# A change to a kernel

A Trainium2 kernel in raw Bass. Each change is traced through the code before it is run; then its result is given, and at the end why.

## The inputs

From the reference program:

~~~python
kernel_name = 'mk_prb_d1_jaxref_r8_dca872'
_drawn_inputs = setup_inputs
def setup_inputs(seed: int=0):
    np.random.seed(seed)
    _w = jnp.asarray
    def _L0_attn_setup():
        import jax, jax.numpy as jnp
        import numpy as np
        EMB = 128
        HEADS = 16
        HEAD_SIZE = EMB // HEADS
        B, T = (2, 256)
        key = jax.random.key(seed)
        k1, k2, k3 = jax.random.split(key, 3)
        x = jax.random.normal(k1, (B, T, EMB), dtype=jnp.float32)
        w_qkv = jax.random.normal(k2, (EMB, 3 * EMB), dtype=jnp.float32) * EMB ** (-0.5)
        w_proj = jax.random.normal(k3, (EMB, EMB), dtype=jnp.float32) * EMB ** (-0.5)
        b_proj = jnp.zeros((EMB,), dtype=jnp.float32)
        return {'x': x, 'w_qkv': w_qkv, 'w_proj': w_proj, 'b_proj': b_proj}
    _L0_attn_in = _L0_attn_setup()
    def _L0_ffn_setup():
        import jax, jax.numpy as jnp
        import numpy as np
        HIDDEN = 128
        INTER = 512
        N_EXPERTS = 8
        TOP_K = 2
        INIT_STD = 0.02
        key = jax.random.key(seed)
        ks = jax.random.split(key, 6)
        x = jax.random.normal(ks[0], (2, 128, HIDDEN), dtype=jnp.float32)
        Wg = jax.random.normal(ks[1], (N_EXPERTS, HIDDEN), dtype=jnp.float32) * INIT_STD
        W1 = jax.random.normal(ks[2], (N_EXPERTS, HIDDEN, INTER), dtype=jnp.float32) * INIT_STD
        b1 = jnp.zeros((N_EXPERTS, INTER), dtype=jnp.float32)
        W2 = jax.random.normal(ks[3], (N_EXPERTS, INTER, HIDDEN), dtype=jnp.float32) * INIT_STD
        b2 = jnp.zeros((N_EXPERTS, HIDDEN), dtype=jnp.float32)
        return {'x': x, 'Wg': Wg, 'W1': W1, 'b1': b1, 'W2': W2, 'b2': b2}
    _L0_ffn_in = _L0_ffn_setup()
    _d = {'L0_attn_x': _L0_attn_in['x'], 'L0_attn_w_qkv': _L0_attn_in['w_qkv'], 'L0_attn_w_proj': _L0_attn_in['w_proj'], 'L0_attn_b_proj': _L0_attn_in['b_proj'], 'L0_ffn_Wg': _L0_ffn_in['Wg'], 'L0_ffn_W1': _L0_ffn_in['W1'], 'L0_ffn_b1': _L0_ffn_in['b1'], 'L0_ffn_W2': _L0_ffn_in['W2'], 'L0_ffn_b2': _L0_ffn_in['b2']}
    _x0 = _d['L0_attn_x']
    _d['L0_attn_x'] = jax.random.normal(jax.random.fold_in(jax.random.key(seed), 1), (4, 1024, 128), dtype=_x0.dtype)
    del _x0
    return _d
def setup_inputs(seed=0):
    import zlib
    import numpy as np
    out = dict(_drawn_inputs(seed))
    spreads = {'L0_attn_b_proj': (0.0, 0.1), 'L0_ffn_b1': (0.0, 0.483), 'L0_ffn_b2': (0.0, 0.1)}
    factors = {}
    for name, (base, spread) in spreads.items():
        noise = np.random.default_rng([zlib.crc32(name.encode()), seed]).standard_normal(out[name].shape)
        drawn = base * np.exp(spread * noise) if base else spread * noise
        out[name] = jnp.asarray(drawn.astype(out[name].dtype))
    for name, factor in factors.items():
        out[name] = (out[name] * factor).astype(out[name].dtype)
    return out
~~~

## The kernel

This version passes the check below. Parts that the changes do not touch are left out, as marked.

~~~python
from contextlib import ExitStack
import concourse.bass as bass
import numpy as np
from concourse import mybir
F32 = mybir.dt.float32
F32R = mybir.dt.float32r
I32 = mybir.dt.int32
ACT = mybir.ActivationFunctionType
ALU = mybir.AluOpType
AX = mybir.AxisListType
B, T, C = 4, 1024, 128
TOK = B * T
P = 128
NT = TOK // P
TPB = T // P
H, D = 16, 8
HG = 4
G4 = H // HG
UNITS = B * G4
E, I = 8, 512
CH = I // P
W = 512
# ... lines 23 to 25 left out
MASKED = -1.0e30
BK = 256
# ... lines 28 to 35 stand in the diff
K_ID, K_MASK, K_U, K_ONE = 0, P, 2 * P, 3 * P
K_RANK = 4 * P
# ... lines 38 to 44 stand in the diff
DIAG = [s for s, (c, j, q, n) in enumerate(SUB) if q == P * j]
MAXES = [(i, 0, P * (i + 1), True, 0) for i in range(4)] + \
# ... lines 47 to 58 stand in the diff
    parts += [("relay", n) for n in range(2)] + [("clear",), ("fetch",), ("relay", 2)]
    parts += [("norm", 1), ("xt", 2), ("stats", 2), ("xt", 3), ("vg", 0), ("norm", 2), ("stats", 3), ("xt", 4), ("vg", 1),
# ... lines 61 to 70 left out
    parts = []
# ... lines 72 to 74 left out
def unit_parts(n):
    parts, f, nf = [], GROUP_OF.get(n), GROUP_OF.get(n + 1)
# ... lines 77 to 80 left out
    def take(count):
        group, todo[:] = todo[:count], todo[count:]
        return group
# ... lines 84 to 89 left out
    def late_values():
        if n > 0:
            parts.extend([("values", n - 1, NS - 1), ("evacuate", n - 1, 1)])
    if n >= 1 and n + 2 < UNITS:
        parts.append(("relay", n + 2))
# ... lines 95 to 108 stand in the diff
        if n == 0:
            count = 8 if s < 4 else 6
        group = take(count)
        if not any(x[0] in full_array for x in parts[here:]):
# ... lines 113 to 120 left out
        if s == 0 and n > 0:
            parts.append(("rows", n, 1))
        if s == 3 and n == 0:
            parts.append(("rows", 0, 1))
        if s == 7 and n + 1 < UNITS:
# ... lines 126 to 135 stand in the diff
            parts.append(("columns", n // G4 - 1, 1))
        if s == 6:
            parts.append(("turn", n, 0))
# ... lines 139 to 148 left out
        if nf is not None and s == 7:
            parts.append(("load_rows", nf))
            if nf == 0:
                parts.extend([("reload",), ("load_up", 0), ("load_down", 0)])
        if nf is not None and s in (10, 11):
            parts.append(("rows_in", nf, s - 10))
        if n < 2:
# ... lines 156 to 166 stand in the diff
    return parts
def schedule():
    parts = setup_parts()
    for n in range(UNITS):
        parts += unit_parts(n)
# ... lines 172 to 178 stand in the diff
         "project": "D", "rows_in": "D", "down": "D"}
AUX = [x for x in SCHED if x[0] in FREES]
AUXI = {x: i for i, x in enumerate(AUX)}
NEXT_AUX = {x: next((y for y in SCHED[i:] if y[0] in FREES), None) for i, x in enumerate(SCHED) if x[0] == "warm"}
WARM = 3
D_AFTER = {x: sum(FREES[y[0]] == "D" for y in AUX[:i + 1]) for i, x in enumerate(AUX)}
A_AFTER = {x: sum(FREES[y[0]] == "A" for y in AUX[:i + 1]) for i, x in enumerate(AUX)}
PAIRS = [x for x in SCHED if x[0] in ("scores", "hidden")]
PAIRI = {x: i for i, x in enumerate(PAIRS)}
# ... lines 188 to 202 left out
def wait(eng, sem, value):
    if value > 0:
        eng.wait_ge(sem, value)
def bcast(ap, n):
    return ap.unsqueeze(len(ap.shape)).to_broadcast([*ap.shape, n])
def mid(ap, n):
    return ap.unsqueeze(1).to_broadcast([ap.shape[0], n, ap.shape[1]])
def layer_kernel(nc, x, w_qkv, w_proj, b_proj, Wg, W1, b1, W2, b2, consts, out):
    ctx = ExitStack()
    with ctx:
        def sb(name, shape, dt=F32):
            return ctx.enter_context(nc.sbuf_tensor(name, shape, dt))
        def sem(name):
            return ctx.enter_context(nc.semaphore(name))
        cst = sb("cst", [P, CONSTS])
        ident, cmask = cst[:, K_ID:K_ID + P], cst[:, K_MASK:K_MASK + P]
# ... lines 219 to 238 stand in the diff
        mneg, mT = sb("mneg", [P, HG, D, 4]), sb("mT", [P, P])
        junk = sb("junk", [P, 3, P])
        ot, rden = sb("ot", [P, 2, W]), sb("rden", [P, 4, HG])
        attn, attnT = sb("attn", [P, TPB, G4, HG, D]), sb("attnT", [P, T])
        hid = sb("hid", [P, GB, CH, BK])
# ... lines 244 to 255 stand in the diff
        tmp = probs[:, :, :, :].rearrange("p a b w -> p (a b w)")
        def gtile(i):
            return tmp[:, i * NT * E:(i + 1) * NT * E].rearrange("p (t e) -> p t e", e=E)
        logits, eq, first1, rest, first2, slotv, ebc = (gtile(i) for i in range(7))
        scan = [tmp[:, 2048 + 512 * i:2048 + 8 * 52 + 512 * i].rearrange("p (t e) -> p t e", e=E) for i in range(2)]
        tmp2 = tmp[:, 3072:4096]
        top1, top2, c1, c2, dlt, ex, den, pos = (tmp2[:, 32 * i:32 * i + 32] for i in range(8))
        cnt8, cnts, nb, cumex, cuminc, basep = (tmp2[:, 256 + 16 * i:256 + 16 * i + 8] for i in range(6))
# ... lines 264 to 278 stand in the diff
        c_loaded, s_loaded, w_loaded = sem("c_loaded"), sem("s_loaded"), sem("w_loaded")
        w1_loaded, p_loaded, b_stored, xs_zero = sem("w1_loaded"), sem("p_loaded"), sem("b_stored"), sem("xs_zero")
        chain, small_zero, smallT_ready, smallT_done = sem("chain"), sem("small_zero"), sem("smallT_ready"), sem("smallT_done")
        pchain, mv_ready, rstd_ready, xn_ready = sem("pchain"), sem("mv_ready"), sem("rstd_ready"), sem("xn_ready")
        wall_ready, wh_done, wl_done = sem("wall_ready"), sem("wh_done"), sem("wl_done")
        w1h_done, w1l_done, w1_stored = sem("w1h_done"), sem("w1l_done"), sem("w1_stored")
        zeroed = sem("zeroed")
        cnt_ready, dlt_ready, ex_ready, slots_ready = sem("cnt_ready"), sem("dlt_ready"), sem("ex_ready"), sem("slots_ready")
        scattered, reloaded, based, gathered = sem("scattered"), [sem(f"reloaded{b}") for b in range(B)], sem("based"), [sem(f"gathered{b}") for b in range(B)]
        relayed = [sem(f"relayed{i}") for i in range(3)]
        aux_ready, aux_d, aux_a, high_done = sem("aux_ready"), sem("aux_d"), sem("aux_a"), sem("high_done")
        sc_ready, sc_done, sel_done, pv_done, ot_evac = sem("sc_ready"), sem("sc_done"), sem("sel_done"), sem("pv_done"), sem("ot_evac")
        mrow_done, negh_done, mneg_ready = sem("mrow_done"), sem("negh_done"), sem("mneg_ready")
# ... lines 292 to 298 stand in the diff
            return aux[AUXI[part] % 3]
        def pair(part):
            return sc[PAIRI[part] % 2]
        @block.sync
        def _(sp):
            for b in range(B):
                sp.dma_start(xn[:, TPB * b:TPB * b + TPB, :], x_v[:, b]).then_inc(x_loaded[b], 16)
                if b == 0:
                    sp.dma_start(wall[:, 0:C], w_qkv[:, C:2 * C]).then_inc(w_loaded, 16)
                    sp.dma_start(wall[:, C:2 * C], w_qkv[:, 0:C]).then_inc(w_loaded, 16)
                    sp.dma_start(wall[:, 2 * C:3 * C], w_qkv[:, 2 * C:3 * C]).then_inc(w_loaded, 16)
# ... lines 310 to 312 left out
            sp.dma_start(b_scr[:, :, 0:CH].rearrange("e p c -> p e c"),
                         b1T.rearrange("p (e c) -> p e c", c=CH)).then_inc(b_stored, 16)
            sp.dma_start(b_scr[:, :, CH:CH + C], b2.unsqueeze(1).to_broadcast([E, P, C])).then_inc(b_stored, 16)
            experts = {}
            for part in SCHED:
                what = part[0]
                if what == "relay":
                    n = part[1]
                    i, rows = n % 3, slice(32 * (n % G4), 32 * (n % G4) + 32)
                    if n < 3:
                        sp.wait_ge(zeroed, 9)
                    else:
                        sp.wait_ge(sc_ready, both(PAIRI, n - 3, NS - 1))
                    if n % G4 == 0:
                        sp.wait_ge(aux_d, D_AFTER["qk", n // G4, 1, 1])
                    for r in range(3):
                        sp.dma_start(kT[i][r:P:4, :].bitcast(F32), (kqh, kql, kqh)[r][rows, 0, :].bitcast(F32)) \
                            .then_inc(relayed[i], 16)
                        sp.dma_start(qT[i][r:P:4, :].bitcast(F32), (kqh, kqh, kql)[r][rows, 1, :].bitcast(F32)) \
                            .then_inc(relayed[i], 16)
                    sp.dma_start(qT[i][3:P:4, :].bitcast(F32), mid(zero[0:32, :], T // P)).then_inc(relayed[i], 16)
# ... lines 334 to 341 stand in the diff
                    sp.dma_start(qT[n % 3][3:P:4, W * c:W * c + W].bitcast(F32), mT[:, :].bitcast(F32)) \
                        .then_inc(rows_set[c], 16)
# ... lines 344 to 348 left out
                elif what == "reload":
                    sp.wait_ge(scattered, 16 * TOPK * NT)
                    for b in range(B):
# ... lines 352 to 396 stand in the diff
                        sp.wait_ge(comb2_done, b + 1)
                    else:
                        sp.wait_ge(aux_d, D_AFTER["project", b, 1])
                    sp.dma_start(out_v[:, b], res[:, TPB * b:TPB * b + TPB, :]).then_inc(stored, 16)
            sp.wait_ge(stored, 16 * B)
        @block.gpsimd
# ... lines 403 to 412 stand in the diff
                    i = part[1]
                    t = slice(TPB * i, TPB * i + TPB)
# ... lines 415 to 432 left out
                elif what == "scatter":
                    t, k = part[1:]
# ... lines 435 to 444 stand in the diff
                    block_ = probs[:, s % 2, 2 * half:2 * half + 2, 0:P]
                    nc.gpsimd.affine_select(out=block_, in_=block_, compare_op=ALU.is_ge, fill=0.0, base=0,
                                            pattern=[[0, 2], [1, P]], channel_multiplier=-1).then_inc(sel_done, 1)
                elif what == "load_up":
                    f = part[1]
                    if f <= B:
                        b = f - 1
                        if b >= 0:
                            pool.wait_ge(reloaded[b], 16)
                            if b == 0:
                                pool.wait_ge(p_loaded, 32)
# ... lines 456 to 471 stand in the diff
            act.wait_ge(small_zero, 1)
            act.dma_start(small[0:32, :], b1.rearrange("e (c p) -> (e c) p", p=P)).then_inc(s_loaded, 16)
            act.dma_start(small[64:72, :], Wg).then_inc(s_loaded, 16)
            for part in SCHED:
# ... lines 476 to 479 left out
                elif what == "xt":
                    r = part[1]
                    act.wait_ge(aux_ready, AUXI[part] + 1)
                    nc.scalar.copy(xh[:, W * r:W * r + W], bank(part)[:, :]).then_inc(high_done, 1)
                elif what == "qk":
                    b, j, c = part[1:]
                    act.wait_ge(aux_ready, AUXI[part] + 1)
# ... lines 487 to 489 left out
                elif what == "vg":
                    tiles = VG_TILES[part[1]]
# ... lines 492 to 509 left out
                elif what == "rows":
                    act.wait_ge(aux_ready, AUXI[part] + 1)
                    i = ROWS[part]
                    for c in range(2):
                        before = sum(1 for x, k in ROWS.items() if k < i and x[2] == c)
                        wait(act, rows_set[c], 16 * before)
                    nc.scalar.copy(mT[:, :].bitcast(F32R), bank(part)[:, 0:P]).then_inc(aux_a, 1)
                elif what == "scores":
                    n, s, half = part[1:]
                    cols = SUB[s][3]
                    if (n, s) == (0, 0):
                        act.wait_ge(slots_ready, 1)
                    act.wait_ge(sc_ready, PAIRI[part] + 1)
                    if s >= 2:
                        act.wait_ge(pv_done, VALS["values", n, s - 2] + 1)
                    elif n > 0:
                        act.wait_ge(pv_done, VALS["values", n - 1, NS - 2 + s] + 1)
                    nc.scalar.activation(probs[:, s % 2, 2 * half:2 * half + 2, 0:cols], pair(part)[:, :, 0:cols],
                                         ACT.Exp).then_inc(sc_done, 1)
# ... lines 529 to 543 stand in the diff
                    act.wait_ge(pv_done, VALS["values", n, 3 if c == 0 else NS - 1] + 1)
                    if ("turn", n - 1, c) in TURNS:
                        act.wait_ge(aux_ready, AUXI["turn", n - 1, c] + 1)
# ... lines 547 to 557 stand in the diff
                    act.wait_ge(aux_ready, AUXI[part] + 1)
                    nc.scalar.copy(attnT[:, W * c:W * c + W], bank(part)[:, :]).then_inc(aux_a, 1)
        @block.tensor
        def _(pe):
            def aux_free(part):
                i = AUXI[part] - 3
                if i >= 0:
                    if FREES[AUX[i][0]] == "D":
                        pe.wait_ge(aux_d, D_AFTER[AUX[i]])
# ... lines 567 to 579 left out
            for part in SCHED:
# ... lines 581 to 583 left out
                if what == "xt":
                    r = part[1]
                    pe.wait_ge(xn_ready, r + 1)
                    for t in range(4):
                        last_ = nc.tensor.transpose(bank(part)[:, P * t:P * t + P], xn[:, 4 * r + t, :], ident)
# ... lines 589 to 597 left out
                elif what == "vg":
                    for i, t in enumerate(VG_TILES[part[1]]):
# ... lines 600 to 603 left out
                        last_ = split_tokens(dst, tok)
# ... lines 605 to 633 left out
                elif what == "values":
                    n, s = part[1:]
                    c, j, q, cols = SUB[s]
# ... lines 637 to 642 left out
                    for h in range(HG):
                        at = H * VD * (TPB * (n // G4) + j) + VD * (HG * (n % G4) + h)
                        last_ = nc.tensor.matmul(ov[32 * h:32 * h + 32, W - cols:W], v[:, at:at + 32],
# ... lines 646 to 654 left out
                elif what == "turn":
                    n, c = part[1:]
                    pe.wait_ge(ot_evac, EVAC["evacuate", n, c] + 1)
                    for t in range(4):
                        last_ = nc.tensor.transpose(bank(part)[:, P * t:P * t + P], ot[:, c, P * t:P * t + P], ident)
                    last_.then_inc(aux_ready, 1)
                elif what == "columns":
                    b, c = part[1:]
                    pe.wait_ge(aux_d, D_AFTER["turn", G4 * b + G4 - 1, c])
                    for t in range(4):
                        last_ = nc.tensor.transpose(bank(part)[:, P * t:P * t + P],
                                                    attn[:, 4 * c + t].rearrange("p g h d -> p (g h d)"), ident)
                    last_.then_inc(aux_ready, 1)
                elif what == "project":
                    b, c = part[1:]
                    pe.wait_ge(aux_a, A_AFTER["columns", b, c])
                    if PROJ[part] == 0:
                        pe.wait_ge(p_loaded, 32)
                    for t in range(4):
                        tok = slice(W * c + P * t, W * c + P * t + P)
                        last_ = nc.tensor.matmul(bank(part)[:, P * t:P * t + P], attnT[:, tok], wp[:, :],
                                                 start=True, stop=True)
                    last_.then_inc(aux_ready, 1)
# ... lines 678 to 704 stand in the diff
            links = [0]
            def link(ins):
# ... lines 707 to 715 left out
            def top_two():
# ... lines 717 to 726 left out
                nc.vector.reduce_sum(cnt8, sel.rearrange("p t e -> p e t"), axis=AX.X).then_inc(cnt_ready, 1)
            def slots():
                dve.wait_ge(aux_d, D_AFTER["prefix",])
# ... lines 730 to 737 left out
                for i, d in enumerate((1, 2, 4, 8, 16)):
                    src, dst = scan[i % 2], scan[1 - i % 2]
                    link(nc.vector.tensor_tensor(dst[:, 16:16 + NT, :], src[:, 16:16 + NT, :],
                                                 src[:, 16 - d:16 - d + NT, :], ALU.add))
                link(nc.vector.tensor_tensor(slotv, scan[1][:, 16:16 + NT, :], mid(basep, NT), ALU.add))
                for k, first in enumerate((first1, first2)):
# ... lines 744 to 750 stand in the diff
                link(nc.vector.tensor_copy(eb[:, :], ebf))
                dve.wait_ge(ex_ready, 1)
# ... lines 753 to 755 left out
            def low_part(part, dst, high, cols):
                dve.wait_ge(high_done, HIGH[part] + 1)
                nc.vector.tensor_tensor(dst, bank(part)[:, 0:cols], high.bitcast(F32), ALU.subtract).then_inc(aux_d, 1)
            def negated_maxima(n, c):
                i = 2 * n + c
                dve.wait_ge(aux_d, LAST_MAX[n, c])
                wait(dve, aux_ready, AUXI["rows", n, 0] + 1 if c else (AUXI["rows", n - 1, 1] + 1 if n else 0))
                nc.vector.reduce_max(mrow[:, :, :], maxes[:, 4 * c:4 * c + 4].rearrange("p t s h -> p t h s"),
                                     axis=AX.X).then_inc(mrow_done, 1)
# ... lines 765 to 772 left out
            for part in SCHED:
                what = part[0]
                if what == "stats":
                    i = part[1]
                    dve.wait_ge(x_loaded[i], 16)
                    for t in range(TPB * i, TPB * i + TPB):
                        last_ = nc.vector.bn_stats(stats[:, t, :], xn[:, t, :])
                    link(last_)
                    for t in range(TPB * i, TPB * i + TPB):
                        last_ = nc.vector.bn_aggr(meanvar[:, t, :], stats[:, t, :])
# ... lines 783 to 803 left out
                elif what == "qk":
                    b, j, c = part[1:]
                    cols = slice(W * c, W * c + W)
                    low_part(part, kql[:, j, cols], kqh[:, j, cols], W)
                elif what == "max":
                    n, m = part[1:]
                    s, h = divmod(m, HG)
                    i, _, cols, diagonal, slot = MAXES[s]
# ... lines 812 to 830 left out
                elif what == "turn":
                    n, c = part[1:]
                    src = bank(part)[:, :].rearrange("p (t h r) -> p t h r", h=HG, r=32)
                    dve.wait_ge(aux_ready, AUXI[part] + 1)
                    nc.vector.reciprocal(rden[:, :, :], src[:, :, :, D]).then_inc(rden_done, 1)
                    dve.wait_ge(rden_done, TURNS[part] + 1)
                    nc.vector.tensor_tensor(attn[:, 4 * c:4 * c + 4, n % G4], src[:, :, :, 0:D], bcast(rden[:, :, :], D),
                                            ALU.mult).then_inc(aux_d, 1)
                elif what == "project":
                    b, c = part[1:]
                    dve.wait_ge(aux_ready, AUXI[part] + 1)
                    dve.wait_ge(based, 2 * b + c + 1)
                    if b == B - 1:
                        dve.wait_ge(comb2_done, B)
                    dst = res[:, TPB * b + 4 * c:TPB * b + 4 * c + 4, :]
                    nc.vector.tensor_tensor(dst, bank(part)[:, :].rearrange("p (t c) -> p t c", c=C), dst,
# ... lines 847 to 863 stand in the diff
                        dve.wait_ge(based, 2 * B)
                    for k in range(TOPK):
                        if k == 1:
                            dve.wait_ge(comb1_done, b + 1)
                        for t in range(TPB * b, TPB * b + TPB):
                            last_ = nc.vector.scalar_tensor_tensor(out=res[:, t, :], in0=yg[k][:, t, :],
                                                                   scalar=r12[:, k, t:t + 1], in1=res[:, t, :],
                                                                   op0=ALU.mult, op1=ALU.add)
                        last_.then_inc((comb1_done, comb2_done)[k], 1)
_INS = ["L0_attn_x", "L0_attn_w_qkv", "L0_attn_w_proj", "L0_attn_b_proj", "L0_ffn_Wg", "L0_ffn_W1", "L0_ffn_b1",
        "L0_ffn_W2", "L0_ffn_b2"]
def shape_constants():
    c = np.zeros((P, CONSTS), np.float32)
    c[:, K_ID:K_ID + P] = np.eye(P)
    c[:, K_MASK:K_MASK + P] = np.triu(np.full((P, P), MASKED), 1)
    c[:, K_U:K_U + P] = np.triu(np.ones((P, P)), 1)
    c[:, K_ONE:K_ONE + P] = 1
# ... lines 881 to 887 stand in the diff
    from concourse.bass_utils import run_bass_kernel_spmd
    nc = bacc.Bacc("TRN2", target_bir_lowering=False, num_devices=1)
    arrays, args = {}, []
    for name in _INS:
        a = np.ascontiguousarray(inputs[name])
        arrays[f"in_{name}"] = a
        args.append(nc.dram_tensor(f"in_{name}", a.shape, mybir.dt.from_np(a.dtype), kind="ExternalInput").ap())
    arrays["shape_consts"] = shape_constants()
    args.append(nc.dram_tensor("shape_consts", (P, CONSTS), F32, kind="ExternalInput").ap())
    args.append(nc.dram_tensor("out_0", (B, T, C), F32, kind="ExternalOutput").ap())
# ... lines 898 to 900 left out
~~~

## The check

Each version is built for the chip and then run in the instruction-level simulator with its race detector on. The run must end, and the outputs must be finite and agree with the reference within bounds. A version can fail by a data race, a semaphore race, a deadlock, NaN or inf, wrong values, a read of memory that it has not written, or a refusal by the build. The simulator fills memory that was never written with NaN and refuses most reads of bytes that still belong to an earlier tile.

## Change 1, to the kernel above

~~~diff
--- before.py
+++ after.py
@@ -28,8 +28,10 @@
 TOPK = 2
 NBLK = (TOPK * TOK - E) // BK + E
 GB = 4
-NGRP = (NBLK + GB - 1) // GB
 SLOTS = NBLK * BK
+XW = C + 1
+SPARE = 6
+BACK = TOPK * TOK + SPARE * P
 THR = TOK // BK
 VD = D + 1
 VPAD = 32
@@ -38,7 +40,8 @@
 K_THR = K_RANK + E
 K_LOWER = K_THR + THR
 K_BLK = K_LOWER + E * E
-CONSTS = K_BLK + NGRP * GB
+K_DEST = K_BLK + NBLK
+CONSTS = K_DEST + TOPK * NT + SPARE
 SUB = [(0, j, P * j, W - P * j) for j in range(4)] + [(1, j, W, W) for j in range(4)] + \
       [(1, j, P * j, T - P * j) for j in range(4, TPB)]
 NS = len(SUB)
@@ -47,12 +50,24 @@
         [x for i in range(4, TPB) for x in ((i, 0, W, False, 1), (i, W, P * (i + 1) - W, True, 0))]
 NM = HG * len(MAXES)
 HALF_M = HG * 4
-FFN_UNIT = list(range(3, 3 + NGRP))
+FFN_UNIT = list(range(3, UNITS - 1))
 GROUP_OF = {u: f for f, u in enumerate(FFN_UNIT)}
-GATHER_UNIT = FFN_UNIT[-1] + 1
+NGRP = len(FFN_UNIT)
+FIRST = [NBLK * f // NGRP for f in range(NGRP + 1)]
 VG_TILES = [list(range(t, min(t + 3, NT))) for t in range(0, NT, 3)]
 def blocks_of(f):
-    return range(GB * f, min(GB * f + GB, NBLK))
+    return range(FIRST[f], FIRST[f + 1])
+def uses(f, i):
+    return sum(FIRST[g + 1] - FIRST[g] > i for g in range(f + 1))
+def user_before(f, i):
+    for g in range(f - 1, -1, -1):
+        if FIRST[g + 1] - FIRST[g] > i:
+            return g, FIRST[g] + i
+    return None
+def sent(lane, f):
+    return len(range(lane, BK // P * FIRST[f], SPARE))
+def half_of(f, i):
+    return [b for b in blocks_of(f) if (b - FIRST[f]) // 2 == i]
 def setup_parts():
     parts = [("weights",), ("stats", 0), ("stats", 1), ("norm", 0), ("xt", 0), ("xt", 1)]
     parts += [("qk", 0, j, c) for c in range(2) for j in range(2)]
@@ -95,14 +110,15 @@
     if f is not None:
         for b in blocks_of(f):
             parts.append(("hidden", f, b))
-            if b % GB == 1:
+            if b - FIRST[f] == 1:
                 late_values()
-            group = take(3)
+            group = take(12 // len(blocks_of(f)))
             parts.extend(group + after_maxima(group))
         if f + 1 < NGRP:
             parts.append(("load_up", f + 1))
     subs = [(b, u) for b in blocks_of(f) for u in range(BK // P)] if f is not None else []
-    full_array = ("rows_in", "turn", "columns", "project", "qk", "down")
+    full_array = ("rows_in", "turn", "columns", "project", "qk", "down", "hidden")
+    step_of = (2, 3, 4, 5, 7, 8) if len(subs) == 6 else range(2, 2 + len(subs))
     here = 0
     for s in range(NS):
         count = -(-len(todo) // (NS - s))
@@ -126,10 +142,10 @@
             parts.append(("rows", n + 1, 0))
         if s == 1 and n > 0:
             parts.append(("turn", n - 1, 1))
-        if 2 <= s < 2 + len(subs):
-            parts.append(("down", f) + subs[s - 2])
-            if s - 2 in (3, len(subs) - 1):
-                parts.append(("store_rows", f, int(s - 2 > 3)))
+        if subs and s - 1 in step_of:
+            parts.append(("send", f) + subs[step_of.index(s - 1)])
+        if subs and s in step_of:
+            parts.append(("down", f) + subs[step_of.index(s)])
         if s == 4:
             parts.append(("evacuate", n, 0))
         if s == 3 and n % G4 == 0 and n > 0:
@@ -156,11 +172,10 @@
             i = 4 + 30 * n + (5 * s + 1) // 2
             for x in range(i, 4 + 30 * n + (5 * s + 6) // 2):
                 parts.append(("scatter", x, 0))
-        if n >= GATHER_UNIT:
-            i = 2 * ((n - GATHER_UNIT) * NS + s)
-            parts.extend(("gather",) + divmod(x, TOPK) for x in range(i, min(i + 2, TOPK * NT)))
-        if n == UNITS - 1 and s in (0, 3, 6, 10):
-            b = (0, 3, 6, 10).index(s)
+        if n == UNITS - 1 and s == 0:
+            parts.extend(("fetch_back", b) for b in range(B))
+        if n == UNITS - 1 and s in (4, 6, 8, 10):
+            b = (4, 6, 8, 10).index(s)
             parts.append(("combine", b))
             if b < B - 1:
                 parts.append(("store", b))
@@ -172,7 +187,7 @@
     n = UNITS - 1
     parts += [("values", n, NS - 1), ("evacuate", n, 1), ("turn", n, 1),
               ("columns", B - 1, 1), ("project", B - 1, 1), ("store", B - 1)]
-    scatters = iter([(t, k) for t in range(NT) for k in range(TOPK)])
+    scatters = iter([(t, k) for k in range(TOPK) for t in range(NT)])
     return [("scatter",) + next(scatters) if x[0] == "scatter" else x for x in parts]
 SCHED = schedule()
 FREES = {"xt": "D", "qk": "D", "vg": "A", "max": "D", "prefix": "D", "rows": "A", "turn": "D", "columns": "A",
@@ -219,20 +234,23 @@
         upper, ones = cst[:, K_U:K_U + P], cst[:, K_ONE:K_ONE + P]
         rank8, thr = cst[:, K_RANK:K_RANK + E], cst[:, K_THR:K_THR + THR]
         lower8 = cst[:, K_LOWER:K_LOWER + E * E].rearrange("p (a b) -> p a b", b=E)
-        blk_no = cst[0:1, K_BLK:K_BLK + NGRP * GB]
+        blk_no = cst[0:1, K_BLK:K_BLK + NBLK]
+        dest = [cst[:, K_DEST + NT * k:K_DEST + NT * k + NT] for k in range(TOPK)]
+        spare = cst[:, K_DEST + TOPK * NT:K_DEST + TOPK * NT + SPARE]
         wall = sb("wall", [P, 3 * C + E])
         wh, wl = sb("wh", [P, 3 * C + E], F32R), sb("wl", [P, 3 * C + E], F32R)
         wp, bp = sb("wp", [P, C]), sb("bp", [P, C])
         small, smallT = sb("small", [P, P]), sb("smallT", [P, 72])
         b1T, wgT = smallT[:, 0:32], smallT[:, 64:72]
-        xn = sb("xn", [P, NT, C])
+        xrow = sb("xrow", [P, NT, XW])
+        xn = xrow[:, :, 0:C]
         xh, xl = sb("xh", [P, TOK], F32R), sb("xl", [P, TOK], F32R)
         stats = sb("stats", [P, NT, 6])
         meanvar, rstd, veps, half_ = sb("meanvar", [P, NT, 2]), sb("rstd", [P, NT]), sb("veps", [P, NT]), sb("half", [P, E])
         kqh, kql = sb("kqh", [P, 2, T], F32R), sb("kql", [P, 2, T], F32R)
         kT = [sb(f"kT{i}", [P, T], F32R) for i in range(3)]
         qT = [sb(f"qT{i}", [P, T], F32R) for i in range(3)]
-        zero = sb("zero", [P, P])
+        zero = sb("zero", [P, C])
         v = sb("v", [P, NT * H * VD + VPAD])
         probs = sb("probs", [P, 2, HG, W])
         maxes, mrow = sb("maxes", [P, TPB, 3, HG]), sb("mrow", [P, 4, HG])
@@ -244,12 +262,13 @@
         w1b = [sb(f"w1b{i}", [P, 2, I], F32R) for i in range(GB)]
         w2b = [sb(f"w2b{i}", [P, CH, C]) for i in range(GB)]
         bias = [sb(f"bias{i}", [P, CH + C]) for i in range(GB)]
-        xsin = sb("xsin", [P, 2 * GB, C])
+        xsin, back = sb("xsin", [P, 2 * GB, XW]), sb("back", [P, 2, 2 * GB], I32)
         xsh, xsl = sb("xsh", [P, GB * BK], F32R), sb("xsl", [P, GB * BK], F32R)
         ysb = sb("ysb", [P, 2 * GB, C])
         r12 = sb("r12", [P, TOPK, NT])
-        posi, eb = sb("posi", [P, TOPK, NT], I32), sb("eb", [1, NGRP * GB], I32)
+        posi, eb = sb("posi", [P, TOPK, NT], I32), sb("eb", [1, NBLK], I32)
         w1_in = hid[:, :, :, :].rearrange("p a b c -> p (a b c)").rearrange("p (e i) -> p e i", i=I)
+        zrow = ysb[:, :, :].rearrange("p a c -> p (a c)")[:, 0:SPARE * XW].rearrange("p (v c) -> p v c", c=XW)
         res = xn
         yg = [xh[:, :].bitcast(F32).rearrange("p (t c) -> p t c", c=C),
               xl[:, :].bitcast(F32).rearrange("p (t c) -> p t c", c=C)]
@@ -264,15 +283,15 @@
         cnts = tmp2[:, 384:400]
         nbc = tmp2[:, 400:528].rearrange("p (e j) -> p e j", j=THR)
         ctmp = tmp2[:, 528:592].rearrange("p (a b) -> p a b", b=E)
-        ebf = tmp2[0:1, 592:592 + NGRP * GB]
-        ebc = tmp2[0:1, 640:640 + NGRP * GB * E].rearrange("p (b e) -> p b e", e=E)
+        ebf = tmp2[0:1, 592:592 + NBLK]
+        ebc = tmp2[0:1, 640:640 + NBLK * E].rearrange("p (b e) -> p b e", e=E)
         sc = [ctx.enter_context(nc.psum_tensor(f"sc{i}", [P, 2, W], F32)) for i in range(2)]
         aux = [ctx.enter_context(nc.psum_tensor(f"aux{i}", [P, W], F32)) for i in range(3)]
         ov = ctx.enter_context(nc.psum_tensor("ov", [P, W], F32))
         w1_scr = nc.dram_tensor("w1_scr", [E, P, 2 * I], F32, kind="Internal").ap()
         b_scr = nc.dram_tensor("b_scr", [E, P, CH + C], F32, kind="Internal").ap()
-        xs = nc.dram_tensor("xs", [SLOTS, C], F32, kind="Internal").ap()
-        ys = nc.dram_tensor("ys", [SLOTS, C], F32, kind="Internal").ap()
+        xs = nc.dram_tensor("xs", [SLOTS, XW], F32, kind="Internal").ap()
+        ys = nc.dram_tensor("ys", [BACK, C], F32, kind="Internal").ap()
         x_v = x.rearrange("b (t p) c -> p b t c", p=P)
         out_v = out.rearrange("b (t p) c -> p b t c", p=P)
         x_loaded = [sem(f"x_loaded{i}") for i in range(B)]
@@ -292,7 +311,8 @@
         rows_set = [sem(f"rows_set{i}") for i in range(2)]
         rden_done = sem("rden_done")
         rows_loaded, up_loaded = sem("rows_loaded"), [sem(f"up_loaded{i}") for i in range(GB)]
-        down_loaded, ys_stored = [sem(f"down_loaded{i}") for i in range(GB)], [sem(f"ys_stored{i}") for i in range(2)]
+        down_loaded = [sem(f"down_loaded{i}") for i in range(GB)]
+        dest_set, back_ready, returned = sem("dest_set"), sem("back_ready"), [sem(f"returned{i}") for i in range(SPARE)]
         comb1_done, comb2_done, stored = sem("comb1_done"), sem("comb2_done"), sem("stored")
         block = ctx.enter_context(nc.Block())
         def bank(part):
@@ -334,8 +354,10 @@
                 elif what == "fetch":
                     sp.dma_start(w1_in, W1.rearrange("e h i -> h e i")).then_inc(w1_loaded, 16)
                 elif what == "clear":
-                    sp.dma_start(xs.rearrange("(t p) c -> p t c", p=P), mid(zero[:, :], NBLK * BK // P)) \
-                        .then_inc(xs_zero, 16)
+                    sp.wait_ge(dest_set, 2)
+                    tiles = xs.rearrange("(g v p) c -> v p g c", p=P, v=SPARE)
+                    for i in range(SPARE):
+                        sp.dma_start(tiles[i], mid(zrow[:, i, :], SLOTS // P // SPARE)).then_inc(xs_zero, 16)
                 elif what == "rows":
                     n, c = part[1:]
                     sp.wait_ge(aux_a, A_AFTER[part])
@@ -352,45 +374,45 @@
                         sp.dma_start(res[:, TPB * b:TPB * b + TPB, :], x_v[:, b]).then_inc(reloaded[b], 16)
                 elif what == "load_rows":
                     f = part[1]
-                    nb_ = len(blocks_of(f))
                     if f == 0:
                         sp.wait_ge(scattered, 16 * TOPK * NT)
                     else:
                         sp.wait_ge(aux_ready, AUXI["rows_in", f - 1, 1] + 1)
-                    sp.dma_start(xsin[:, 0:2 * nb_, :],
-                                 xs[GB * BK * f:GB * BK * f + BK * nb_].rearrange("(t p) c -> p t c", p=P)) \
+                        sp.wait_ge(back_ready, f)
+                    sp.dma_start(xsin[:, 0:2 * len(blocks_of(f)), :],
+                                 xs[BK * FIRST[f]:BK * FIRST[f + 1]].rearrange("(t p) c -> p t c", p=P)) \
                         .then_inc(rows_loaded, 16)
                 elif what == "load_up":
                     f = part[1]
                     if f == 0:
                         sp.wait_ge(slots_ready, 1)
                         sp.wait_ge(w1_stored, 16 * E)
-                    for b in blocks_of(f):
-                        if b >= GB:
-                            sp.wait_ge(sc_ready, PAIRI["hidden", f - 1, b - GB] + 1)
+                    for i, b in enumerate(blocks_of(f)):
+                        if user_before(f, i):
+                            sp.wait_ge(sc_ready, PAIRI[("hidden",) + user_before(f, i)] + 1)
                         experts[b] = sp.value_load(eb[0:1, b:b + 1], min_val=0, max_val=E - 1)
-                        sp.dma_start(w1b[b % GB][:, :, :].bitcast(F32).rearrange("p a i -> p (a i)"),
+                        sp.dma_start(w1b[i][:, :, :].bitcast(F32).rearrange("p a i -> p (a i)"),
                                      w1_scr[bass.ds(experts[b], 1)].rearrange("o p f -> p (o f)")) \
-                            .then_inc(up_loaded[b % GB], 16)
+                            .then_inc(up_loaded[i], 16)
                 elif what == "load_down":
                     f = part[1]
                     if f == 0:
                         sp.wait_ge(b_stored, 32)
-                    for b in blocks_of(f):
-                        if b >= GB:
-                            sp.wait_ge(aux_d, D_AFTER["down", f - 1, b - GB, 1])
-                        sp.dma_start(w2b[b % GB][:, :, :], W2[bass.ds(experts[b], 1)].rearrange("o (c p) h -> p (o c) h", p=P)) \
-                            .then_inc(down_loaded[b % GB], 16)
-                        sp.dma_start(bias[b % GB][:, :], b_scr[bass.ds(experts[b], 1)].rearrange("o p f -> p (o f)")) \
-                            .then_inc(down_loaded[b % GB], 16)
-                elif what == "store_rows":
-                    f, i = part[1:]
-                    mine = [b for b in blocks_of(f) if b % GB // 2 == i]
-                    nb_ = len(mine)
-                    sp.wait_ge(aux_d, D_AFTER["down", f, mine[-1], 1])
-                    row = GB * BK * f + 2 * BK * i
-                    sp.dma_start(ys[row:row + BK * nb_].rearrange("(t p) c -> p t c", p=P),
-                                 ysb[:, GB * i:GB * i + 2 * nb_, :]).then_inc(ys_stored[i], 16)
+                    for i, b in enumerate(blocks_of(f)):
+                        if user_before(f, i):
+                            sp.wait_ge(aux_d, D_AFTER[("down",) + user_before(f, i) + (1,)])
+                        sp.dma_start(w2b[i][:, :, :], W2[bass.ds(experts[b], 1)].rearrange("o (c p) h -> p (o c) h", p=P)) \
+                            .then_inc(down_loaded[i], 16)
+                        sp.dma_start(bias[i][:, :], b_scr[bass.ds(experts[b], 1)].rearrange("o p f -> p (o f)")) \
+                            .then_inc(down_loaded[i], 16)
+                elif what == "fetch_back":
+                    b = part[1]
+                    for lane in range(SPARE):
+                        sp.wait_ge(returned[lane], 16 * sent(lane, NGRP))
+                    sp.wait_ge(aux_ready, AUXI["qk", B - 1, 1, 1] + 1)
+                    rows = ys[TOPK * T * b:TOPK * T * (b + 1)].rearrange("(t p k) c -> k p t c", p=P, k=TOPK)
+                    for k in range(TOPK):
+                        sp.dma_start(yg[k][:, TPB * b:TPB * b + TPB, :], rows[k]).then_inc(gathered[b], 16)
                 elif what == "store":
                     b = part[1]
                     if b < B - 1:
@@ -403,10 +425,14 @@
         def _(pool):
             nc.gpsimd.memset(small[:, :], 0.0).then_inc(small_zero, 1)
             nc.gpsimd.memset(half_[:, :], -0.5).then_inc(pchain, 1)
+            nc.gpsimd.memset(zrow[:, :, 0:C], 0.0)
             nc.gpsimd.memset(zero[:, :], 0.0).then_inc(zeroed, 1)
             for i in range(3):
                 nc.gpsimd.memset(kT[i][:, :].bitcast(F32), 1.0).then_inc(zeroed, 1)
             chains = 1
+            pool.wait_ge(c_loaded, 16)
+            nc.gpsimd.tensor_copy(zrow[:, :, C], spare).then_inc(dest_set, 1)
+            nc.gpsimd.tensor_copy(xrow[:, :, C], dest[0]).then_inc(dest_set, 1)
             for part in SCHED:
                 what = part[0]
                 if what == "stats":
@@ -435,10 +461,14 @@
                     if (t, k) == (0, 0):
                         pool.wait_ge(slots_ready, 1)
                         pool.wait_ge(xn_ready, 2 * B)
-                        pool.wait_ge(xs_zero, 16)
+                        pool.wait_ge(xs_zero, 16 * SPARE)
+                    if (t, k) == (0, 1):
+                        pool.wait_ge(scattered, 16 * NT)
+                        nc.gpsimd.tensor_copy(xrow[:, :, C], dest[1]).then_inc(dest_set, 1)
+                        pool.wait_ge(dest_set, 3)
                     nc.gpsimd.indirect_dma_start(
                         out=xs[:, :], out_offset=bass.IndirectOffsetOnAxis(ap=posi[:, k, t:t + 1], axis=0),
-                        in_=xn[:, t, :], in_offset=None).then_inc(scattered, 16)
+                        in_=xrow[:, t, :], in_offset=None).then_inc(scattered, 16)
                 elif what == "scores" and part[2] in DIAG:
                     s, half = part[2:]
                     pool.wait_ge(sc_done, PAIRI[part] + 1)
@@ -456,16 +486,21 @@
                             for c in range(2):
                                 dst = res[:, TPB * b + 4 * c:TPB * b + 4 * c + 4, :]
                                 nc.gpsimd.tensor_tensor(dst, dst, mid(bp[:, :], 4), ALU.add).then_inc(based, 1)
-                elif what == "gather":
-                    t, k = part[1:]
-                    if (t, k) == (0, 0):
-                        for i in range(2):
-                            pool.wait_ge(ys_stored[i], 16 * NGRP)
-                        pool.wait_ge(aux_ready, AUXI["qk", B - 1, 1, 1] + 1)
+                elif what == "rows_in" and part[2] == 1:
+                    f = part[1]
+                    subs = BK // P * len(blocks_of(f))
+                    pool.wait_ge(rows_loaded, 16 * (f + 1))
+                    nc.gpsimd.tensor_copy(back[:, f % 2, 0:subs], xsin[:, 0:subs, C]).then_inc(back_ready, 1)
+                elif what == "send":
+                    f, b, u = part[1:]
+                    i = BK // P * (b - FIRST[f]) + u
+                    pool.wait_ge(back_ready, f + 1)
+                    pool.wait_ge(aux_d, D_AFTER["down", f, b, u])
+                    lane, turn_ = (BK // P * b + u) % SPARE, (BK // P * b + u) // SPARE
+                    wait(pool, returned[lane], 16 * turn_)
                     nc.gpsimd.indirect_dma_start(
-                        out=yg[k][:, t, :], out_offset=None, in_=ys[:, :],
-                        in_offset=bass.IndirectOffsetOnAxis(ap=posi[:, k, t:t + 1], axis=0)) \
-                        .then_inc(gathered[t // TPB], 16)
+                        out=ys[:, :], out_offset=bass.IndirectOffsetOnAxis(ap=back[:, f % 2, i:i + 1], axis=0),
+                        in_=ysb[:, i, :], in_offset=None).then_inc(returned[lane], 16)
         @block.scalar
         def _(act):
             act.dma_start(cst[:, :], consts).then_inc(c_loaded, 16)
@@ -529,15 +564,16 @@
                 elif what == "hidden":
                     f, b = part[1:]
                     act.wait_ge(sc_ready, PAIRI[part] + 1)
-                    act.wait_ge(down_loaded[b % GB], 32 * (f + 1))
-                    if f == 0:
+                    i = b - FIRST[f]
+                    act.wait_ge(down_loaded[i], 32 * uses(f, i))
+                    if user_before(f, i):
+                        act.wait_ge(aux_ready, AUXI[("down",) + user_before(f, i) + (1,)] + 1)
+                    else:
                         act.wait_ge(w1l_done, E)
-                    else:
-                        act.wait_ge(aux_ready, AUXI["down", f - 1, b - GB, 1] + 1)
                     for ch in range(CH):
-                        last_ = nc.scalar.activation(hid[:, b % GB, ch, :],
+                        last_ = nc.scalar.activation(hid[:, i, ch, :],
                                                      pair(part)[:, ch // 2, BK * (ch % 2):BK * (ch % 2) + BK],
-                                                     ACT.Gelu, bias=bias[b % GB][:, ch:ch + 1])
+                                                     ACT.Gelu, bias=bias[i][:, ch:ch + 1])
                     last_.then_inc(sc_done, 1)
                 elif what == "evacuate":
                     n, c = part[1:]
@@ -547,11 +583,10 @@
                     nc.scalar.copy(ot[:, c, :], ov[:, :]).then_inc(ot_evac, 1)
                 elif what == "rows_in":
                     f, i = part[1:]
-                    cols = P * 2 * len([b for b in blocks_of(f) if b % GB // 2 == i])
+                    cols = BK * len(half_of(f, i))
                     act.wait_ge(aux_ready, AUXI[part] + 1)
                     if f > 0:
-                        last = max(b for b in blocks_of(f - 1) if b % GB // 2 == i)
-                        act.wait_ge(sc_ready, PAIRI["hidden", f - 1, last] + 1)
+                        act.wait_ge(sc_ready, PAIRI["hidden", f - 1, half_of(f - 1, i)[-1]] + 1)
                     nc.scalar.copy(xsh[:, W * i:W * i + cols], bank(part)[:, 0:cols]).then_inc(high_done, 1)
                 elif what == "columns":
                     b, c = part[1:]
@@ -678,27 +713,29 @@
                 elif what == "rows_in":
                     f, i = part[1:]
                     pe.wait_ge(rows_loaded, 16 * (f + 1))
-                    for t in range(2 * len([b for b in blocks_of(f) if b % GB // 2 == i])):
-                        last_ = nc.tensor.transpose(bank(part)[:, P * t:P * t + P], xsin[:, GB * i + t, :], ident)
+                    for t in range(BK // P * len(half_of(f, i))):
+                        last_ = nc.tensor.transpose(bank(part)[:, P * t:P * t + P], xsin[:, GB * i + t, 0:C], ident)
                     last_.then_inc(aux_ready, 1)
                 elif what == "hidden":
                     f, b = part[1:]
                     wait(pe, sc_done, PAIRI[part] - 1)
-                    pe.wait_ge(up_loaded[b % GB], 16 * (f + 1))
-                    pe.wait_ge(aux_d, D_AFTER["rows_in", f, b % GB // 2])
-                    cols = slice(BK * (b % GB), BK * (b % GB) + BK)
+                    i = b - FIRST[f]
+                    pe.wait_ge(up_loaded[i], 16 * uses(f, i))
+                    pe.wait_ge(aux_d, D_AFTER["rows_in", f, i // 2])
+                    cols = slice(BK * i, BK * i + BK)
                     for ch in range(CH):
                         last_ = split_product(pair(part)[:, ch // 2, BK * (ch % 2):BK * (ch % 2) + BK],
-                                              w1b[b % GB][:, 0, P * ch:P * ch + P], w1b[b % GB][:, 1, P * ch:P * ch + P],
+                                              w1b[i][:, 0, P * ch:P * ch + P], w1b[i][:, 1, P * ch:P * ch + P],
                                               xsh[:, cols], xsl[:, cols])
                     last_.then_inc(sc_ready, 1)
                 elif what == "down":
                     f, b, u = part[1:]
                     pe.wait_ge(sc_done, PAIRI["hidden", f, b] + 1)
-                    pe.wait_ge(down_loaded[b % GB], 32 * (f + 1))
+                    i = b - FIRST[f]
+                    pe.wait_ge(down_loaded[i], 32 * uses(f, i))
                     for ch in range(CH):
-                        last_ = nc.tensor.matmul(bank(part)[:, 0:C], hid[:, b % GB, ch, P * u:P * u + P],
-                                                 w2b[b % GB][:, ch, :], start=(ch == 0), stop=(ch == CH - 1))
+                        last_ = nc.tensor.matmul(bank(part)[:, 0:C], hid[:, i, ch, P * u:P * u + P],
+                                                 w2b[i][:, ch, :], start=(ch == 0), stop=(ch == CH - 1))
                     last_.then_inc(aux_ready, 1)
         @block.vector
         def _(dve):
@@ -744,7 +781,7 @@
                     link(nc.vector.tensor_tensor(eq, first, slotv, ALU.mult))
                     link(nc.vector.reduce_sum(pos, eq, axis=AX.X))
                     link(nc.vector.tensor_copy(posi[:, k, :], pos))
-                n_ = NGRP * GB
+                n_ = NBLK
                 link(nc.vector.tensor_tensor(ebc, bcast(blk_no, E), mid(cuminc[0:1, :], n_), ALU.is_ge))
                 link(nc.vector.reduce_sum(ebf, ebc, axis=AX.X))
                 link(nc.vector.tensor_scalar(ebf, ebf, float(E - 1), None, ALU.min))
@@ -847,17 +884,20 @@
                                             ALU.add).then_inc(aux_d, 1)
                 elif what == "rows_in":
                     f, i = part[1:]
-                    cols = P * 2 * len([b for b in blocks_of(f) if b % GB // 2 == i])
+                    cols = BK * len(half_of(f, i))
                     low_part(part, xsl[:, W * i:W * i + cols], xsh[:, W * i:W * i + cols], cols)
                 elif what == "down":
                     f, b, u = part[1:]
+                    i = b - FIRST[f]
                     dve.wait_ge(aux_ready, AUXI[part] + 1)
-                    wait(dve, ys_stored[b % GB // 2], 16 * f)
-                    nc.vector.tensor_tensor(ysb[:, 2 * (b % GB) + u, :], bank(part)[:, 0:C], bias[b % GB][:, CH:CH + C],
+                    if i == 0 and u == 0:
+                        for lane in range(SPARE):
+                            wait(dve, returned[lane], 16 * sent(lane, f))
+                    nc.vector.tensor_tensor(ysb[:, BK // P * i + u, :], bank(part)[:, 0:C], bias[i][:, CH:CH + C],
                                             ALU.add).then_inc(aux_d, 1)
                 elif what == "combine":
                     b = part[1]
-                    dve.wait_ge(gathered[b], 16 * TOPK * TPB)
+                    dve.wait_ge(gathered[b], 16 * TOPK)
                     if b < B - 1:
                         dve.wait_ge(aux_d, D_AFTER["project", b, 1])
                     else:
@@ -881,7 +921,10 @@
     c[:, K_RANK:K_RANK + E] = np.arange(E, 0, -1)
     c[:, K_THR:K_THR + THR] = BK * np.arange(THR)
     c[:, K_LOWER:K_LOWER + E * E] = np.tril(np.ones((E, E)), -1).reshape(-1)
-    c[:, K_BLK:K_BLK + NGRP * GB] = np.arange(NGRP * GB)
+    c[:, K_BLK:K_BLK + NBLK] = np.arange(NBLK)
+    for k in range(TOPK):
+        c[:, K_DEST + NT * k:K_DEST + NT * k + NT] = TOPK * (P * np.arange(NT)[None, :] + np.arange(P)[:, None]) + k
+    c[:, K_DEST + TOPK * NT:] = TOPK * TOK + P * np.arange(SPARE)[None, :] + np.arange(P)[:, None]
     return c
 def kernel(**inputs):
     import concourse.bacc as bacc
~~~

### Trace

**Step 1, the hunks in order.**
- Constants: `NGRP` is dropped here; `XW` = 129, `SPARE` = 6 and `BACK` = 8960 appear; `cst` gains destination columns.
- Schedule helpers: `FFN_UNIT` becomes units 3..14, blocks are split by `FIRST`, and `uses`, `user_before`, `sent`, `half_of` are new.
- `unit_parts`: `take` count, `hidden` in `full_array`, `step_of`, `send` for `store_rows`, `fetch_back` for `gather`, later combines; `schedule`: scatters with k outermost.
- Buffers: `xn` is a view of `xrow`, `xsin` widens, `back` is new, `zrow` aliases `ysb`, `xs` has 129 columns, `ys` has 8960 rows.
- Semaphores: `ys_stored` goes; `dest_set`, `back_ready`, `returned[6]` come.
- SP: `clear`, `load_rows`, `load_up`, `load_down`, `fetch_back`. Pool: setup copies, scatter, `back` copy, send.
- ACT, PE, DVE: slot `i = b - FIRST[f]` replaces `b % GB`; new waits. `shape_constants` fills the columns.

**Step 2, sizes.** NBLK = 8184//256 + 8 = 39 and SLOTS = 9984, which is 78 tiles. NGRP = 12; `FIRST` is 0,3,6,9,13,16,19,22,26,29,32,35,39. Groups have 3 blocks, except f = 3, 7, 11 with 4. CONSTS = 639 + 64 + 6 = 709. `ebf` ends at 631 and `ebc` at 640 + 312 = 952, inside 1024. `zrow` takes 774 of `ysb`'s 1024 elements.

**Step 3, does SBUF still fit?** All declarations are printed. Bytes per partition: cst 2836, wall/wh/wl 4704, wp/bp 1024, small/smallT 800, xrow 16512, xh/xl 32768, statistics group 1312, kqh/kql 16384, kT/qT 24576, zero 512, v 18560, probs 16384, maxes/mrow 448, mneg/mT/junk 2560, ot/rden 4160, attn/attnT 8192, hid 16384, w1b 16384, w2b 8192, bias 2112, xsin 4128, back 64, xsh/xsl 8192, ysb 4096, r12/posi/eb 668. The sum is 211,952. The Trainium skill's SBUF page gives about 208 KiB usable. Rounding each tensor to 32 bytes adds about 80. About 800 bytes remain, so it fits, narrowly.

**Step 4, clear.** Is `zrow` complete before SP reads it? Pool issues `memset(zrow[:, :, 0:C])` without an increment, then two copies, each with `dest_set`. Each Q7 core takes its instructions in order, and an instruction completes when all eight are done, so a later completion covers the memset. SP has `sp.wait_ge(dest_set, 2)`. `tiles` is [6][128, 13, 129]; the source is `mid(zrow[:, i, :], 13)`. The shapes match, and tile number g·6+v gives lane v. Six increments of 16 are awaited in full by `16 * SPARE`.

Pool's `c_loaded` wait hangs on ACT's first DMA only, so no cycle forms. `zeroed` keeps its one increment from `zero`.

**Step 5, scatter.** First trip (0,0): the `xs_zero` wait follows SP's `dest_set` wait, so destination column 0 is in place. Trip (0,1): 32 DMAs have been issued, `scattered` reaches 512 only when all have landed, then the column is overwritten and `dest_set` 3 awaited. Trip (31,1) is the 64th. Column k holds 2·token + k, at most 8191. The source row is 129 wide and so is `xs`. The x load into columns 0:C and the Pool copy into column C touch disjoint bytes. Whether a left-out line flattens `xn` cannot be seen.

**Step 6, xsin and back.** `load_rows` f waits PE's last transpose of f−1 and `back_ready` ≥ f, so both readers of `xsin` are finished. Pool copies `xsin[:, 0:subs, C]` to int32; every value is below 2^24 and exact.

Could `back[:, f % 2]` be overwritten while sends of f−2 still read it? Sends of f−1 stand at s = 3..10, before `rows_in` (f,1) at s = 11. Each waits `aux_d` for a down of f−1, and DVE's first down of f−1 waited `returned` for every send below f−1. That closes it by `wait(dve, returned[lane], 16 * sent(lane, f))`.

**Step 7, sends.** f = 0: tiles 0..5, lanes 0..5, turn 0. f = 3: FIRST 9, tiles 18..25; tile 18 has turn 3 and waits 48; tile 24, lane 0, waits 64. f = 11: tiles 70..77; tile 77 is lane 5, turn 12, waits 192. Could two sends hit the same spare row? A spare index is 8192 + 128·lane + p, and same-lane sends are serialised at the full count. Real destinations occur once each. One DMA in flight per semaphore also meets the DMA page's warning on shared semaphores.

`sent(lane, f)` counts tiles below 2·FIRST[f]: for f = 3 it is 3 per lane, for f = 12 it is 13. `ysb` is therefore free before its rewrite. The first `ysb` write also follows the `zrow` reads, through `xs_zero`, `scattered` and `rows_loaded`.

**Step 8, slot counters.** For i = 3, `uses` is 1, 2, 3 at f = 3, 7, 11; `up_loaded[3]` receives 16 each time and `down_loaded[3]` 32. At f = 3, `user_before` is None: `w1b[3]` is covered by the `w1_stored` wait earlier on SP, and `hid` slot 3 by `act.wait_ge(w1l_done, E)`. At f = 4, i = 0 the predecessor is block 9 and its `hidden` and `down` keys exist. `half_of` returns 2 blocks, then 1 or 2. When a three-block group comes before a four-block one, the fourth quarter of `xsh` was last read by a much older `hidden` on PE's in-order queue.

**Step 9, schedule order.** With 6 subs, downs fall at s = 2,3,4,5,7,8 and sends at 3,4,5,6,8,9; with 8, downs at 2..9, sends at 3..10. Each send follows its down. DVE's wait in group f looks back to sends of an earlier unit, which look back to earlier downs: no cycle. `b - FIRST[f] == 1` occurs once in every group, so `late_values` runs once.

**Step 10, fetch_back.** In unit 15 SP waits 16·13 = 208 per lane, all 78 sends. All 8192 real `ys` rows are then written, as each token fills two slots. `"(t p k) c -> k p t c"` reads row 2·(128t+p)+k, matching step 5. `yg` overlays `xh`/`xl`, whose readers precede both the `qk` wait and unit 14's downs. Each b gets two DMAs on its own `gathered[b]`, awaited at 32. Combine at s = 4,6,8,10 comes later in SP and DVE order.

**Step 11, weighing.** No fault has appeared. Doubts are the narrow SBUF margin and left-out uses of `xn`. The riskiest new access is the indirect write into `ys` with shared spare rows; `wait(pool, returned[lane], 16 * turn_)` closes it. The forecast is a pass.

Verdict before the run: it passes the check (chance of passing: 82 in 100).

### Result

The version passed the check. It also gave the right result on a Trainium2 chip.

## Why change 1 passed

A near version failed with a semaphore race:

~~~text
SemaphoreRace: Pool (I-1988) waits for semaphore $169 returned >= 304, which can be met by Pool (I-1945) (incremented it to 304) and also by Pool (I-1979) (incremented it to 384): on hardware the wait may pass after either.
~~~

From that version to this one (the hunks that bear on the fault; one other is left out):

~~~diff
--- before.py
+++ after.py
@@ -65,6 +65,6 @@
             return g, FIRST[g] + i
     return None
-def subs_before(f):
-    return BK // P * FIRST[f]
+def sent(lane, f):
+    return len(range(lane, BK // P * FIRST[f], SPARE))
 def half_of(f, i):
     return [b for b in blocks_of(f) if (b - FIRST[f]) // 2 == i]
@@ -313,5 +313,5 @@
         rows_loaded, up_loaded = sem("rows_loaded"), [sem(f"up_loaded{i}") for i in range(GB)]
         down_loaded = [sem(f"down_loaded{i}") for i in range(GB)]
-        dest_set, back_ready, returned = sem("dest_set"), sem("back_ready"), sem("returned")
+        dest_set, back_ready, returned = sem("dest_set"), sem("back_ready"), [sem(f"returned{i}") for i in range(SPARE)]
         comb1_done, comb2_done, stored = sem("comb1_done"), sem("comb2_done"), sem("stored")
         block = ctx.enter_context(nc.Block())
@@ -490,6 +491,4 @@
                     subs = BK // P * len(blocks_of(f))
                     pool.wait_ge(rows_loaded, 16 * (f + 1))
-                    if f > 1:
-                        pool.wait_ge(returned, 16 * subs_before(f - 1))
                     nc.gpsimd.tensor_copy(back[:, f % 2, 0:subs], xsin[:, 0:subs, C]).then_inc(back_ready, 1)
                 elif what == "send":
@@ -498,8 +497,9 @@
                     pool.wait_ge(back_ready, f + 1)
                     pool.wait_ge(aux_d, D_AFTER["down", f, b, u])
-                    wait(pool, returned, 16 * (BK // P * b + u + 1 - SPARE))
+                    lane, turn_ = (BK // P * b + u) % SPARE, (BK // P * b + u) // SPARE
+                    wait(pool, returned[lane], 16 * turn_)
                     nc.gpsimd.indirect_dma_start(
                         out=ys[:, :], out_offset=bass.IndirectOffsetOnAxis(ap=back[:, f % 2, i:i + 1], axis=0),
-                        in_=ysb[:, i, :], in_offset=None).then_inc(returned, 16)
+                        in_=ysb[:, i, :], in_offset=None).then_inc(returned[lane], 16)
         @block.scalar
         def _(act):
@@ -892,5 +892,6 @@
                     dve.wait_ge(aux_ready, AUXI[part] + 1)
                     if i == 0 and u == 0:
-                        wait(dve, returned, 16 * subs_before(f))
+                        for lane in range(SPARE):
+                            wait(dve, returned[lane], 16 * sent(lane, f))
                     nc.vector.tensor_tensor(ysb[:, BK // P * i + u, :], bank(part)[:, 0:C], bias[i][:, CH:CH + C],
                                             ALU.add).then_inc(aux_d, 1)
~~~

The easiest place to break is the return scatter. Tiles of one lane share 128 spare rows of `ys`, and several sends are in flight. `wait(pool, returned[lane], 16 * turn_)` keeps it right: a lane's semaphore has one DMA in flight, so only the preceding tile of that lane can bring it to 16 * turn_.

The near version had one `returned` for all sends and waited `16 * (BK // P * b + u + 1 - SPARE)`. The value 304 is 16·19, so the waiting send is tile 24 (24 + 1 − 6 = 19). The removed wait with `subs_before(f - 1)` gives an even count of sends, so it cannot be the one named. By then 24 sends are issued, and 384 is 16·24. Later sends can therefore supply the count while tile 18, the 19th send, is unfinished. Tile 18 is also lane 0, the same spare rows. Now tile 24 waits for 64 on lane 0, which by then only tiles 0, 6, 12 and 18 can have incremented.

The rule comes from the message, and the Trainium skill's DMA page says the same: one semaphore per in-flight slot. The `back` wait could go because DVE's `wait(dve, returned[lane], 16 * sent(lane, f))` already orders it.

The trace in hindsight. The forecast was right, and step 7 decided it: it traced lanes and turns (tile 24, lane 0, waits 64) and tied one DMA per semaphore to the skill's warning. One sentence of step 8 is false for f = 3, without harm: no earlier group has a fourth block, so no older `hidden` had read the fourth quarter of `xsh`; the sentence holds for f = 7 and 11. Recounted: 211,952 bytes in step 3, the `FIRST` list, the 78 tiles, the turns 3, 4 and 12, and 208 per lane. Two steps lean on left-out lines: step 8, on what `w1_stored` covers for `w1b[3]`, and step 10, on the last readers of `xh` and `xl`. Step 5 says itself that other uses of `xn` are unseen. The result settles both doubts of step 11: the tensors fit, and the view of `xrow` is accepted where `xn` is used. The chip run agrees.

To carry over. When a change keeps several DMAs in flight and waits for an older one of them, check that each wait value can be reached only by the DMAs it means. A separate semaphore per in-flight lane, with the next send waiting for the lane's full count, gives that; one shared counter, waited for at a count that later sends in flight can also supply, does not.
